# A change to a kernel

A Trainium2 kernel in raw Bass. Each change is traced through the code before it is run; then its result is given, and at the end why.

## The inputs

From the reference program:

~~~python
kernel_name = 'mk_seq_postln_d1_jaxref_r8_d91f28'
~~~

The reference program's inputs, by name, type and shape:

~~~text
L0_attn_x: float32 [8, 512, 256]
L0_attn_w_qkv: float32 [256, 768]
L0_attn_w_out: float32 [256, 256]
L0_ffn_gate_w: float32 [16, 256]
L0_ffn_gate_b: float32 [16]
L0_ffn_w1: float32 [16, 176, 256]
L0_ffn_b1: float32 [16, 176]
L0_ffn_w2: float32 [16, 256, 176]
L0_ffn_b2: float32 [16, 256]
L0_ffn_w3: float32 [16, 176, 256]
L0_ffn_b3: float32 [16, 176]
L0_ffn_ws1: float32 [352, 256]
L0_ffn_bs1: float32 [352]
L0_ffn_ws2: float32 [256, 352]
L0_ffn_bs2: float32 [256]
L0_ffn_ws3: float32 [352, 256]
L0_ffn_bs3: float32 [352]
~~~

## The kernel

This version passes the check below. Parts that the changes do not touch are left out, as marked.

~~~python
from contextlib import ExitStack
import numpy as np
import concourse.bass as bass
from concourse import mybir
P = 128
B, S, D = 8, 512, 256
HEADS, HD = 16, 16
E, H, HS, TOP_K = 16, 176, 352, 6
KD = D // P
QT = S // P
GH = 4
NG = HEADS // GH
# ... lines 13 to 17 left out
FILLS = 11
T_ALL = B * S
PAY = 276
ID_COL = D + E
CAP = T_ALL + P
UNUSED_ROW = E * CAP
BLOCKS = 208
UNROLL = 8
HK = H // 2
UP, W2_AT = 2 * H, 4 * H
W_COLS = W2_AT + 2 * D
W_E = 2 * W_COLS
BIAS_AT, BIAS_K, DOWN_K = 96, 98, 100
ST = 3
HALF = 2
HT_TOK = HALF * P
HALVES = T_ALL // HT_TOK
HC1 = 10
T1 = ST * HC1
T_SH = ST * HALVES
# ... lines 38 to 40 left out
TWO_ONES = float(np.array([0x3F803F80], np.uint32).view(np.float32)[0])
ABOVE_ALL = 3.3e38
PROB_FILLS = [(kt, (2 * pair + i,)) for kt in (0, 1) for pair in range(2) for i in range(2)] + [
# ... lines 44 to 50 stand in the diff
)
FILLS_OF_SUB = [
    [2, 1, 2, 2, 0, 2, 0, 2],
# ... lines 54 to 94 left out
QK = NEXT_BATCH[:4]
# ... lines 96 to 110 left out
EPILOGUE_AT = {2: ("t0", "t1"), 4: ("p0", "p1"), 6: ("x0", "x1"), 8: ("r",), 10: ("d",)}
NORMALIZE_TILE, SOFTMAX_TILE, STORE_X1_TILE, RANK_TILE = 5, 9, 8, 10
SCATTERS_UP_TO_INVERSE = 9
# ... lines 114 to 122 stand in the diff
SPLIT_FIRST_X1_AT = (3, 4)
CLEARED, CONSTS = 10, 15
GAP, GAP2 = 352, 3160
# ... lines 126 to 130 left out
def has(b, g, stage):
    first, last = isinstance(b, int) and b == 0, isinstance(b, int) and b == B - 1
# ... lines 133 to 138 left out
def fill_no(b, key):
    if isinstance(b, int) and b == 0:
        return fill_of(len(PROLOGUE) + MISC_FIRST.index(key) + 1)
    keys = list(MISC)
    if isinstance(b, int) and b == B - 1:
# ... lines 144 to 148 left out
assert len(MISC) % 2 == 0
def epilogue_fill(stage):
    return fill_of(FILLS_BEFORE_EPILOGUE + EPILOGUE.index(stage) + 1)
def postln_layer(nc, xT, x, wqk, wv, wo, gw, gb, ws, we, b13, b2s, out):
    fp32, f32r, bf16 = mybir.dt.float32, mybir.dt.float32r, mybir.dt.bfloat16
    i32, u32 = mybir.dt.int32, mybir.dt.uint32
# ... lines 155 to 161 stand in the diff
        return where.enter_context(nc.sbuf_tensor(name, shape, dt))
    def sa(name, shape, dt=fp32):
        return sb(name, shape, dt, phase_a)
    with ctx:
        x1_d = nc.dram_tensor("x1_d", (T_ALL + P, D), fp32).ap()
        z_d = nc.dram_tensor("z_d", (T_ALL + P, D), fp32).ap()
# ... lines 168 to 175 left out
        bias = sb("bias13", [P, 2, ST])
        b2_rows = sb("b2_rows", [P, D])
        select = sb("select", [P, P], f32r)
        row_mask = sb("row_mask", [P, 1])
# ... lines 180 to 184 left out
        combine = sb("combine", [P, UNROLL])
        tokens = sb("tokens", [P, UNROLL], u32)
# ... lines 187 to 198 left out
        values = [sa(f"values{n}", [P, QT, HEADS, 32]) for n in range(2)]
# ... lines 200 to 226 left out
        before = sa("before", [P, P], bf16)
# ... lines 228 to 248 left out
        index = [sa(f"index{n}", [P, QT * TOP_K], u32) for n in range(2)]
        raw0 = probs[0][:].rearrange("p h t -> p (h t)")
        wqk_raw, wv_raw, wo_raw = raw0[:, 0:1024], raw0[:, 1024:1536], raw0[:, 1536:2048]
        phase_a.close()
        w_raw = [sb(f"w_raw{n}", [P, W_COLS], where=phase_w) for n in range(2)]
        phase_w.close()
        xb_hi = [sb(f"xb_hi{n}", [P, KD, P], f32r) for n in range(2)]
        xb_lo = [sb(f"xb_lo{n}", [P, KD, P], f32r) for n in range(2)]
        hb = [sb(f"hb{n}", [P, H]) for n in range(2)]
# ... lines 258 to 263 stand in the diff
        X1T = [sb(f"x1T_{n}", [P, 2, KD, HT_TOK], f32r) for n in range(2)]
        w_shared = sb("ws_hi_lo", [P, ST, 2, 6, P], f32r)
        W = [w_shared[:, :, n] for n in range(2)]
        z_sb = [sb(f"z_sb{n}", [P, HALF, D], where=phase_z) for n in range(2)]
        x1T_raw = [sb(f"x1T_raw{n}", [P, KD, HT_TOK], where=phase_z) for n in range(2)]
        phase_z.close()
        y_sb = [sb(f"y_sb{n}", [P, D]) for n in range(4)]
        xb = [sb(f"xb{n}", [P, PAY]) for n in range(4)]
        w_all = sb("we_hi_lo", [P, E, 2, W_COLS], f32r, phase_b)
        w_flat = w_all[:].rearrange("p e n c -> p (e n c)")
        phase_b.close()
# ... lines 275 to 278 left out
        fin_mv = sb("fin_mv", [P, HALVES, HALF, 2])
        fin_var = sb("fin_var", [P, HALVES, HALF])
        fin_rstd = sb("fin_rstd", [P, HALVES, HALF])
# ... lines 282 to 288 stand in the diff
        PROLOGUE_BANKS = [psum[:, n, :] for n in (0, 1, 2, 3, 6, 7)]
        uv_ps = [psum[:, n, :] for n in range(2)]
        y_ps = [psum[:, 4 + n, :] for n in range(2)]
        xt_ps = [psum[:, n, :] for n in (2, 6)]
        ht_ps = [psum[:, n, :] for n in (3, 7)]
        tables_ps = psum[:, 3, :]
# ... lines 295 to 313 left out
        sm_free = sem("sm_free")
# ... lines 315 to 332 left out
        index_done = sem("index_done")
        scattered = [sem(f"scattered{n}") for n in range(2)]
        table_step = sem("table_step")
        pad_rows_done = sem("pad_rows_done")
        pad_stored = sem("pad_stored")
        blocks_full = sem("blocks_full")
        blocks_done = sem("blocks_done")
        tables_loaded = sem("tables_loaded")
# ... lines 341 to 344 left out
        small_loaded = sem("small_loaded")
        z_set = sem("z_set")
        wt_hi = sem("wt_hi")
# ... lines 348 to 353 stand in the diff
        uv_tile_full = sem("uv_tile_full")
        gated_done = sem("gated_done")
        hidden_done = sem("hidden_done")
        h_hi_done = sem("h_hi_done")
        h_lo_done = sem("h_lo_done")
        down_done = sem("down_done")
# ... lines 360 to 372 left out
        hb_ones = sem("hb_ones")
# ... lines 374 to 392 left out
        SCATTERS = QT * TOP_K
# ... lines 394 to 403 left out
        def split_x1_of(T):
            return T // ST + 1 if T % ST == 1 and T // ST + 1 < HALVES else None
        def tokens_of(rows, t):
            return rows[t * S:t * S + S].rearrange("(q p) d -> p q d", p=P)
        def settle(eng, passed):
            eng.sem_inc(passed, 1)
# ... lines 410 to 418 stand in the diff
            sp.dma_start(wqk_raw, wqk).then_inc(wqk_loaded, 16)
            sp.dma_start(xT_raw[:], xT[0]).then_inc(xT_loaded, 16)
            sp.dma_start(wv_raw, wv).then_inc(w_loaded, 16)
# ... lines 422 to 424 left out
            def load_stack(nb, par, n):
                dst, blocks = ((stack_q[par], Q_BLOCKS), (stack_k[par], K_BLOCKS))[n]
                bank, count = fill_no(nb - 1, key_of(QK[2 * n + 1]))
                for part, (ready, value) in enumerate(((misc_free[bank], count), (part_m_done, 4 * nb + 2 * n + 2),
# ... lines 429 to 439 left out
            def iteration(b, par):
                last = isinstance(b, int) and b == LAST
                first = isinstance(b, int) and b == 0
# ... lines 443 to 476 left out
            def load_w(i):
                if i >= 2:
                    sp.wait_ge(wt_lo, i - 1)
                if i < ST:
                    sp.dma_start(w_raw[i % 2][:, 0:6 * P], ws[i]).then_inc(wt_loaded[i % 2], 16)
                else:
                    sp.dma_start(w_raw[i % 2][:], we[W_ORDER[i - ST]]).then_inc(wt_loaded[i % 2], 16)
# ... lines 484 to 496 left out
            def store_pads():
                sp.wait_ge(pad_rows_done, 1)
                for e in range(0, E, 4):
# ... lines 500 to 502 left out
                    for r in rows:
                        sp.dma_start(xs_d[bass.ds(r, P), :], pad_block[:]).then_inc(pad_stored, 16)
            def load_tables():
                sp.wait_ge(blocks_done, 1)
                for q in range(4):
                    sp.dma_start(tables[0:1, q, :], table_rows[q:q + 1, :]).then_inc(tables_loaded, 16)
            def shared_tiles():
                for i in range(8, W_ON_SP):
# ... lines 511 to 516 stand in the diff
                    rows += nc.values_load_multi_w_load_instructions(
                        table[0:1, bass.ds(j0 + q, 4)], engines=[mybir.EngineType.SP], min_val=0,
                        max_val=UNUSED_ROW, skip_runtime_bounds_check_because="clamped to the unused row")[1]
                if first:
                    sp.wait_ge(pad_stored, 16 * (E + 1))
                    for n in range(2):
# ... lines 523 to 528 stand in the diff
                    sp.dma_start(xb[k % 4][:], xs_d[bass.ds(rows[k], P), :]).then_inc(xb_loaded[k % 4], 16)
            def load_final(i):
                rows = slice(i * HT_TOK, i * HT_TOK + HT_TOK)
                for dst, src in ((fin_x, x1_d), (fin_z, z_d)):
                    sp.dma_start(dst[i][:], src[rows].rearrange("(q p) d -> p q d", p=P)).then_inc(fin_loaded[i], 16)
# ... lines 534 to 541 left out
            for n, (dst, blocks) in enumerate(((stack_q[0], Q_BLOCKS), (stack_k[0], K_BLOCKS))):
                for bank in range(2):
                    sp.wait_ge(misc_free[bank], n + 1)
# ... lines 545 to 555 left out
            late = T_ALL + P - HC1 * HT_TOK
            sp.dma_start(z_d[HC1 * HT_TOK:T_ALL + P].rearrange("(q p) d -> p q d", p=P),
                         b2_rows[:].unsqueeze(1).to_broadcast([P, late // P, D])).then_inc(z_set, 16)
            sp.dma_start(x1_d[T_ALL:T_ALL + P], b2_rows[:]).then_inc(z_set, 16)
            sp.wait_ge(cleared, CLEARED)
            sp.wait_ge(consts, CONSTS)
            sp.dma_start(xs_d[UNUSED_ROW:UNUSED_ROW + P, :], pad_block[:]).then_inc(pad_stored, 16)
# ... lines 563 to 565 left out
            sp.wait_ge(tables_loaded, 64)
            by_blocks(sp, load_blocks)
            sp.wait_ge(y_full, BLOCKS)
            for hc in range(HC1 + 2, HALVES):
                load_x1T(hc)
            for n in range(2):
                sp.wait_ge(added[n], 16 * (BLOCKS // 2))
# ... lines 573 to 578 left out
        def _(pe):
            def fill(no, banks=shared):
                bank, count = no
                pe.wait_ge(misc_free[bank], count - 1)
                return banks[bank], misc_full[bank]
            def three_pass(dst, lhs, rhs):
                n = 0
                for k in range(KD):
                    for a, b in PARTS3:
                        last = nc.tensor.matmul(dst, lhs(a, k), rhs(b, k), start=n == 0, stop=n == 3 * KD - 1)
                        n += 1
# ... lines 590 to 598 stand in the diff
                    head = GH * g + h
                    dst = sm[bank][:, i * width:(i + 1) * width]
                    nc.tensor.matmul(dst, stack_q[par][0:STACK, head, qt * P:qt * P + P],
                                     stack_k[par][0:STACK, head, 0:width], start=True, stop=False)
                    last = nc.tensor.matmul(dst[:, width - P:width], ident_bf[:], causal[:], start=False, stop=True)
                last.then_inc(sm_full, 1)
            def scores(G, par, g, s):
                for f in PROB_FILLS_OF_SUB[s]:
                    kt, heads = PROB_FILLS[f]
                    n = SF * G + f
                    if not (isinstance(n, int) and n < ST_BANKS):
                        pe.wait_ge(exp_done, n - (ST_BANKS - 1))
                    width = S - kt * P
                    for i, h in enumerate(heads):
                        head = GH * g + h
                        last = nc.tensor.matmul(st[f % ST_BANKS][:, i * width:(i + 1) * width],
# ... lines 615 to 618 left out
            def attend(G, par, g, kt):
                if kt == 0 and not (isinstance(G, int) and G == 0):
                    pe.wait_ge(rows_used, G)
                pe.wait_ge(mask_done, 4 * G + (kt + 1))
                for j in range(GH):
                    last = nc.tensor.matmul(ov[32 * j:32 * j + 32, kt * P:S], values[par][:, kt, GH * g + j, :],
# ... lines 625 to 638 left out
            def transpose_max(misc, full, G, gpar):
                pe.wait_ge(sm_free, FILLS * G + FILLS)
# ... lines 641 to 647 left out
            def transpose_rows(misc, full, src, k):
                for qt in range(QT):
                    last = nc.tensor.transpose(misc[:, qt * P:qt * P + P], src[:, qt, k * P:k * P + P], ident[:])
# ... lines 651 to 681 left out
            def misc_stage(b, g, stage, bank, tp=0):
                misc, full = bank
# ... lines 684 to 703 left out
            def iteration(b, par):
                whole = isinstance(b, int)
# ... lines 706 to 737 left out
            for G in range(2):
                for f in range(FILLS):
                    scores_for_max(G, 0, G, f)
                    if (G, f) == (1, 1):
                        for bank in range(2):
                            pe.wait_ge(misc_free[bank], 3)
# ... lines 744 to 756 left out
            def shared_up(T):
                t, hc, n = T % ST, T // ST, T % 2
                if T < ST:
                    pe.wait_ge(wt_lo, t + 1)
                if t == 0:
                    pe.wait_ge(x1T_lo_done, hc + 1)
                if T in (T1, T1 + 1):
                    pe.wait_ge(hb_done, BLOCKS - 1 + T - T1)
                elif T >= 2:
                    pe.wait_ge(hidden_done, T - 1)
                src = X1T[hc % 2]
                for i in range(2):
                    last = three_pass(uv_ps[n][:, i * HT_TOK:(i + 1) * HT_TOK], lambda a, k: W[a][:, t, 2 * i + k, :],
                                      lambda b, k: src[:, b, k, :])
                last.then_inc(uv_tile_full, 1)
            def shared_down(T):
                t, hc, n = T % ST, T // ST, T % 2
                pe.wait_ge(h_lo_done, T + 1)
                if t == 0 and hc in (HC1, HC1 + 1):
                    pe.wait_ge(y_out, BLOCKS - 1 + hc - HC1)
                elif t == 0 and hc >= 2:
                    pe.wait_ge(z_done, hc - 1)
                for j in range(HALF):
                    for m, (a, b) in enumerate(PARTS3):
                        last = nc.tensor.matmul(
                            y_ps[hc % 2][:, j * D:j * D + D], (h_hi, h_lo)[a][n][:, j * P:j * P + P],
                            W[b][:, t, 4:6, :].rearrange("p d n -> p (d n)"),
                            start=t == 0 and j == 0 and m == 0, stop=t == ST - 1 and m == 2, skip_group_check=True)
                last.then_inc(down_done, 1)
# ... lines 786 to 797 left out
            def block_up(j0, k, at, first):
# ... lines 799 to 802 left out
                nc.tensor.matmul(uv, select[0:BIAS_K, :], w_flat[0:BIAS_K, bass.ds(at + W_COLS + W2_AT, UP)],
                                 start=True, stop=False)
                for d in range(KD):
                    for a, b in PARTS3:
                        last = nc.tensor.matmul(uv, (xb_hi, xb_lo)[a][k % 2][:, d, :],
                                                w_flat[:, bass.ds(at + b * W_COLS + d * UP, UP)], start=False,
# ... lines 809 to 818 left out
            def block_down(j0, k, at, early):
# ... lines 820 to 826 left out
                for d in range(KD):
                    for a, b in PARTS3:
                        rows = DOWN_K if (d, a, b) == (KD - 1, 0, 1) else HK
                        last = nc.tensor.matmul(y, (hb_hi, hb_lo)[a][k % 2][0:rows, d, :],
                                                w_flat[0:rows, bass.ds(at + b * W_COLS + W2_AT + d * D, D)],
# ... lines 832 to 834 left out
            def blocks(j0, first, last):
                ats = [] if first else [nc.snap(r, min_val=0, max_val=W_E * (E - 1)) for r in two_before]
                for q in range(0, UNROLL, 4):
                    ats += nc.values_load_multi_w_load_instructions(
                        offsets[0:1, bass.ds(j0 + q, 4)], engines=[mybir.EngineType.PE], min_val=0,
                        max_val=W_E * (E - 1), skip_runtime_bounds_check_because="an expert's number times a size")[1]
# ... lines 841 to 846 stand in the diff
                    if not (last and k >= UNROLL - 2):
                        x_rows(*moved(j0, k + 2))
                    if not (first and k < 2):
                        block_down(*moved(j0, k - 2), ats[k - 2] if k >= 2 else earlier[k], first)
                for r, at in zip(two_before, ats[UNROLL - 2:]):
                    nc.regs_mov(r, at)
            pe.wait_ge(exp_done, SF * NG * B)
            for T in range(T1):
# ... lines 855 to 859 left out
                    block_tables()
            shared_down(T1 - 2)
            shared_down(T1 - 1)
# ... lines 863 to 869 stand in the diff
            earlier = [nc.snap(r, min_val=0, max_val=W_E * (E - 1)) for r in two_before]
            end = BLOCKS - UNROLL
            shared_up(T1)
            block_hT(end, UNROLL - 1, False)
            block_down(end, UNROLL - 2, earlier[0], False)
            shared_up(T1 + 1)
            block_down(end, UNROLL - 1, earlier[1], False)
            for T in range(T1 + 2, T_SH):
# ... lines 878 to 882 left out
        def _(act):
            def copy(dst, src, scale=1.0):
                return nc.scalar.activation(dst, src, ACT.Copy, scale=scale)
            def probabilities(G, fills):
                for f in fills:
                    kt, heads = PROB_FILLS[f]
                    n, width = len(heads), S - kt * P
                    act.wait_ge(st_full, SF * G + (f + 1))
                    if not (isinstance(G, int) and G == 0):
                        act.wait_ge(pv_done, 4 * G + (kt - 3))
                    nc.scalar.activation(probs[kt][:, heads[0]:heads[0] + n, :],
                                         st[f % ST_BANKS][:, 0:n * width].rearrange("p (h t) -> p h t", h=n),
                                         ACT.Exp).then_inc(exp_done, 1)
            def split_w(i):
                e = W_ORDER[i - ST] if i >= ST else None
                if e == AFTER_SCORES:
                    act.wait_ge(st_full, SF * NG * B)
                if e == AFTER_ATTEND:
                    act.wait_ge(pv_done, 4 * NG * B)
# ... lines 902 to 916 stand in the diff
                else:
                    if i == ST:
                        act.wait_ge(mask_set, 3)
                    copy(w_all[:, e, 0, 0:W2_AT], w_raw[i % 2][:, 0:W2_AT])
                    copy(w_all[:, e, 0, W2_AT:W_COLS], w_raw[i % 2][:, W2_AT:W_COLS], row_mask[:, 0:1]).then_inc(
                        wt_hi, 1)
            def split_x(nb):
                act.wait_ge(xT_loaded, 16 * (nb + 1))
                copy(XT[0][:], xT_raw[:]).then_inc(xT_hi_done, 1)
            def transposed(misc, k):
                copy(t_hi[:, k, :], misc)
                return copy(t_raw[:, k, :], misc)
            def misc_stage(b, g, stage, no, misc=None):
# ... lines 930 to 932 left out
                bank, count = no
                act.wait_ge(misc_full[bank], count)
                if misc is None:
                    misc = shared[bank]
                if stage in QK:
# ... lines 938 to 940 left out
                    if tile == 0 and not (isinstance(b, int) and b == -1):
                        act.wait_ge(stack_loaded, 192 * (b + 1))
                    if not (isinstance(m, int) and m < 2):
                        act.wait_ge(part_l_done, m - 1)
                    copy(parts[tile // 2][0][:, tile % 2, :], misc, scale)
                    copy(rest[:, tile % 2, :], misc, scale).then_inc(misc_free[bank], 1)
                elif stage[0] == "v":
                    f = int(stage[1])
                    dst = values[(b + 1) % 2 if isinstance(b, int) else g][:, 2 * f:2 * f + 2, :, 0:HD]
                    copy(dst, misc.rearrange("p (q h d) -> p q h d", q=2, h=HEADS)).then_inc(misc_free[bank], 1)
                elif stage == "m":
                    G = 4 * b + (g + 1)
                    if not (isinstance(G, int) and G == 0):
                        act.wait_ge(shift_step, 3 * G)
                    if not (isinstance(G, int) and G < 2):
                        act.wait_ge(shift_loaded, 48 * (G - 1))
                    copy(shift_parts[(g + 1) % 2][0][:], misc[0:E, 0:P], -1.0)
                    copy(shift[:], misc[0:E, 0:P], -1.0).then_inc(misc_free[bank], 1)
                elif stage[0] == "t":
# ... lines 960 to 962 left out
                    transposed(misc, k).then_inc(misc_free[bank], 1)
                elif stage[0] == "x":
                    k = int(stage[1])
                    act.wait_ge(t_lo_done, 4 * t + (k + 1))
                    transposed(misc, k).then_inc(misc_free[bank], 1)
            def middle_part(nb, tile):
                act.wait_ge(rest_done, 4 * nb + (tile + 1))
                copy(parts[tile // 2][1][:, tile % 2, :], rest[:, tile % 2, :]).then_inc(part_m_done, 1)
            def read_attn(G):
                act.wait_ge(pv_done, 4 * G + 4)
                if not (isinstance(G, int) and G == 0):
                    act.wait_ge(recip_done, G)
                copy(attn_T[:], ov).then_inc(attn_T_done, 1)
# ... lines 976 to 978 left out
            def split_x1(hc):
                src, loaded, value = raw_x1T(hc)
                act.wait_ge(loaded, value)
                if hc >= 2 and hc != HC1 + 1:
                    act.wait_ge(uv_tile_full, ST * (hc - 1))
                copy(X1T[hc % 2][:, 0], src[:]).then_inc(x1T_hi_done, 1)
            def iteration(b, par):
                whole = isinstance(b, int)
                for g in range(NG):
                    G = 4 * b + g
                    for s in range(SUBS):
# ... lines 990 to 1001 left out
                        if whole and b == LAST and (g, s) in FIRST_W_AT:
                            split_w(FIRST_W_AT[g, s])
# ... lines 1004 to 1007 left out
            copy(WQK[0][:].rearrange("p k t m -> p (k t m)"), wqk_raw).then_inc(w_hi_done, 1)
            split_x(0)
            act.wait_ge(w_loaded, 32)
            copy(WV[0][:].rearrange("p k n -> p (k n)"), wv_raw).then_inc(w_hi_done, 1)
            copy(WO[0][:].rearrange("p k n -> p (k n)"), wo_raw).then_inc(w_hi_done, 1)
            act.wait_ge(gw_loaded, 32)
            copy(GW[:, :, 0:E], gw_raw[:]).then_inc(w_hi_done, 1)
# ... lines 1015 to 1027 left out
            def silu(T):
# ... lines 1029 to 1032 left out
                nc.scalar.activation(hidden[n][:], uv_ps[n][:, 0:HT_TOK], ACT.Silu,
                                     bias=bias[:, 0, T % ST:T % ST + 1]).then_inc(gated_done, 1)
            def high(T):
                act.wait_ge(hidden_done, T + 1)
                if T >= 2:
                    act.wait_ge(down_done, T - 1)
                copy(h_hi[T % 2][:], hidden[T % 2][:]).then_inc(h_hi_done, 1)
            def high_x(j0, k, early):
# ... lines 1041 to 1043 left out
                copy(xb_hi[k % 2][:], xt_ps[k % 2][:, 0:D].rearrange("p (d t) -> p d t", d=KD)).then_inc(x_hi_done, 1)
            def high_h(j0, k, early):
# ... lines 1046 to 1050 left out
                copy(hb_hi[k % 2][0:HK], ht_ps[k % 2][0:HK, 0:D].rearrange("p (d t) -> p d t", d=KD)).then_inc(
# ... lines 1052 to 1057 left out
            def weigh(j0, k, early):
# ... lines 1059 to 1061 left out
                    act.wait_ge(added[k % 2], 8 * j0 + 16 * (k // 2 - 1))
                elif k == 0:
                    for n in range(2):
# ... lines 1065 to 1070 stand in the diff
                        high_h(*moved(j0, k - 2), first)
                    if not (first and k < 3):
                        weigh(*moved(j0, k - 3), first)
# ... lines 1074 to 1079 stand in the diff
                for q in range(HALF):
                    last = nc.scalar.activation(fin_x[i][:, q, :], fin_x[i][:, q, :], ACT.Identity,
                                                bias=fin_shift[:, m, q:q + 1], scale=fin_rstd[:, m, q:q + 1])
                last.then_inc(fin_done, 1)
            act.wait_ge(small_loaded, 32)
            def load_x1T(hc):
# ... lines 1086 to 1088 left out
                if hc == HC1 + 1:
                    act.wait_ge(uv_tile_full, T1)
                act.dma_start(buf[:], x1T_of(hc)).then_inc(loaded, 16)
            def load_w(i):
                act.wait_ge(wt_lo, i - 1)
                act.dma_start(w_raw[i % 2][:], we[W_ORDER[i - ST]]).then_inc(wt_loaded[i % 2], 16)
# ... lines 1095 to 1102 left out
            for T in range(T1):
# ... lines 1104 to 1108 left out
                if T % ST == ST - 1 and T // ST + 3 < HC1 + 1:
                    load_x1T(T // ST + 3)
# ... lines 1111 to 1114 left out
                if T in W_ITEM_AT:
                    split_w(W_ITEM_AT[T])
                if T in W_LOAD_AT:
                    load_w(W_LOAD_AT[T])
                epilogue(T)
                if T >= 6 and T % ST == 0:
                    store_z((T - 6) // ST)
                if T == T1 - 1:
                    load_x1T(HC1 + 1)
                if T == STORE_X1_TILE:
# ... lines 1125 to 1139 stand in the diff
            silu(T1 + 1)
            high(T1)
            split_x1(HC1 + 1)
            weigh(end, UNROLL - 1, False)
            for T in range(T1 + 2, T_SH):
# ... lines 1145 to 1154 left out
        def _(dve):
            def split_w(i):
                dve.wait_ge(wt_hi, i + 1)
                if i < ST:
                    nc.vector.tensor_tensor(W[1][:, i],
                                            w_raw[i % 2][:, 0:6 * P].rearrange("p (s n) -> p s n", s=6),
                                            W[0][:, i].bitcast(fp32), ALU.subtract).then_inc(wt_lo, 1)
                else:
                    e = W_ORDER[i - ST]
                    nc.vector.tensor_tensor(w_all[:, e, 1, :], w_raw[i % 2][:], w_all[:, e, 0, :].bitcast(fp32),
                                            ALU.subtract).then_inc(wt_lo, 1)
            def low_x1(hc):
                src = raw_x1T(hc)[0]
                dve.wait_ge(x1T_hi_done, hc + 1)
                nc.vector.tensor_tensor(X1T[hc % 2][:, 1], src[:], X1T[hc % 2][:, 0].bitcast(fp32),
                                        ALU.subtract).then_inc(x1T_lo_done, 1)
            def maxima(G, g, f, gpar):
# ... lines 1172 to 1178 stand in the diff
                for qt in (2 * f, 2 * f + 1):
                    last = nc.vector.bn_stats(stats[:, qt, :], src[:, qt, 0:D])
                last.then_inc(step, 1)
# ... lines 1182 to 1186 left out
            def normalize(buf, done, tiles=range(QT)):
                for qt in tiles:
                    last = nc.vector.tensor_scalar(buf[:, qt, 0:D], buf[:, qt, 0:D], mean_var[:, qt, 0:1],
                                                   rstd[:, qt:qt + 1], ALU.subtract, ALU.mult)
                last.then_inc(done, 1)
            def misc_stage(b, tp, stage, no):
                t = b - 1
                if stage[0] == "p":
                    f = int(stage[1])
                    bank, count = no
                    dve.wait_ge(misc_full[bank], count)
                    if f == 0:
                        dve.wait_ge(xres_loaded, 16 * (t + 1))
                        if not (isinstance(t, int) and t < 2):
                            dve.wait_ge(scattered[tp], (t - tp) * (8 * SCATTERS))
                    nc.vector.tensor_tensor(x1p[tp][:, 2 * f:2 * f + 2, 0:D],
                                            banks_of(b)[bank].rearrange("p (q d) -> p q d", q=2),
                                            x_res[:, 2 * f:2 * f + 2, :], ALU.add).then_inc(misc_free[bank], 1)
# ... lines 1205 to 1207 left out
            def banks_of(b):
                return shared_late if isinstance(b, int) and b == B else shared
            def rest_of(nb, tile, no):
                dve.wait_ge(misc_free[no[0]], no[1])
                nc.vector.tensor_tensor(rest[:, tile % 2, :], rest[:, tile % 2, :],
                                        parts[tile // 2][0][:, tile % 2, :], ALU.subtract).then_inc(rest_done, 1)
            def low_x_of(nb):
                dve.wait_ge(xT_hi_done, nb + 1)
                nc.vector.tensor_tensor(XT[1][:], xT_raw[:], XT[0][:].bitcast(fp32), ALU.subtract).then_inc(
                    xT_lo_done, 1)
            def split_shift(G, gpar, no, step):
                high, mid, low = shift_parts[gpar]
                if step == 0:
                    dve.wait_ge(misc_free[no[0]], no[1])
                    nc.vector.tensor_tensor(shift_rest[:], shift[:], high[:], ALU.subtract).then_inc(shift_step, 1)
# ... lines 1223 to 1225 left out
                else:
                    dve.wait_ge(shift_step, 3 * G + 2)
                    nc.vector.tensor_tensor(low[:], shift_rest[:], mid[:], ALU.subtract).then_inc(shift_step, 1)
# ... lines 1229 to 1239 left out
            def route(t, tp, no, part):
# ... lines 1241 to 1248 left out
                elif part == 1:
# ... lines 1250 to 1252 left out
                    nc.vector.tensor_tensor(logits[:], logits[:], top[:].unsqueeze(2).to_broadcast([P, QT, E]),
                                            ALU.subtract).then_inc(router_step, 1)
# ... lines 1255 to 1272 left out
                else:
# ... lines 1274 to 1279 left out
                    if not (isinstance(t, int) and t < 2):
# ... lines 1281 to 1286 left out
            def rank(t, tp, no):
                bank, count = no
                full = banks_of(t + 1)[bank]
                dve.wait_ge(misc_full[bank], count)
# ... lines 1291 to 1293 left out
                nc.vector.tensor_tensor(carry[:], full[:, QT * E:QT * E + E], carry[:], ALU.add).then_inc(
                    misc_free[bank], 1)
# ... lines 1296 to 1302 left out
                nc.vector.tensor_scalar(index[tp][:].rearrange("p (q k) -> p q k", q=QT), top_place[:, :, 0:TOP_K],
                                        1.0, None, ALU.subtract).then_inc(index_done, 1)
            def expert_rows(no):
                dve.wait_ge(misc_free[no[0]], no[1])
                nc.vector.tensor_scalar(pad_rows[:], carry[0:1, :], 1.0, None, ALU.subtract).then_inc(pad_rows_done, 1)
                nc.vector.tensor_tensor(full_steps[:], carry[:].unsqueeze(2).to_broadcast([P, E, T_ALL // P]), step[:],
# ... lines 1309 to 1335 left out
            def block_tables():
                dve.wait_ge(blocks_full, 1)
                nc.vector.tensor_copy(table_rows[:], tables_ps[0:4, 0:P])
                nc.vector.tensor_copy(block_e[:], tables_ps[:, P:3 * P]).then_inc(blocks_done, 1)
            def iteration(b, par):
                whole = isinstance(b, int)
                for g in range(NG):
                    G = 4 * b + g
                    for s in range(SUBS):
# ... lines 1345 to 1372 left out
                        if whole and b == LAST and (g, s) in FIRST_W_AT:
                            split_w(FIRST_W_AT[g, s])
# ... lines 1375 to 1422 left out
            for n, ((hi, lo), raw, names) in enumerate(
# ... lines 1424 to 1426 left out
                nc.vector.tensor_tensor(lo[:].rearrange(names), raw, hi[:].bitcast(fp32).rearrange(names),
                                        ALU.subtract).then_inc(w_lo_done, 1)
                if n == 0:
                    dve.wait_ge(xT_hi_done, 1)
                    nc.vector.tensor_tensor(XT[1][:], xT_raw[:], XT[0][:].bitcast(fp32), ALU.subtract).then_inc(
                        xT_lo_done, 1)
            dve.wait_ge(w_hi_done, 4)
            nc.vector.tensor_tensor(GW[:, :, E:2 * E], gw_raw[:], GW[:, :, 0:E].bitcast(fp32),
                                    ALU.subtract).then_inc(w_lo_done, 1)
# ... lines 1436 to 1442 left out
            nc.vector.tensor_tensor(row_mask[:], scan_ones[:, 0:1], ident[:, BIAS_AT + 1:BIAS_AT + 2],
                                    ALU.subtract).then_inc(mask_set, 1)
            dve.wait_ge(mask_set, 2)
            nc.vector.tensor_tensor(row_mask[:], row_mask[:], ident[:, BIAS_AT + 3:BIAS_AT + 4],
                                    ALU.subtract).then_inc(mask_set, 1)
            ones(1)
            for G in range(2):
                for f in range(FILLS):
# ... lines 1451 to 1455 left out
            def hide(T):
                n = T % 2
                dve.wait_ge(gated_done, T + 1)
                nc.vector.scalar_tensor_tensor(hidden[n][:], uv_ps[n][:, HT_TOK:2 * HT_TOK],
                                               bias[:, 1, T % ST:T % ST + 1], hidden[n][:], ALU.add,
                                               ALU.mult).then_inc(hidden_done, 1)
            def low(T):
                dve.wait_ge(h_hi_done, T + 1)
                nc.vector.tensor_tensor(h_lo[T % 2][:], hidden[T % 2][:], h_hi[T % 2][:].bitcast(fp32),
                                        ALU.subtract).then_inc(h_lo_done, 1)
            def shared_out(hc):
                dve.wait_ge(down_done, ST * (hc + 1))
# ... lines 1468 to 1471 left out
            def low_x(j0, k, early):
                dve.wait_ge(x_hi_done, j0 + (k + 1))
                nc.vector.tensor_tensor(xb_lo[k % 2][:], xt_ps[k % 2][:, 0:D].rearrange("p (d t) -> p d t", d=KD),
                                        xb_hi[k % 2][:].bitcast(fp32), ALU.subtract).then_inc(x_lo_done, 1)
            def low_h(j0, k):
                dve.wait_ge(hb_hi_done, j0 + (k + 1))
                nc.vector.tensor_tensor(hb_lo[k % 2][0:HK], ht_ps[k % 2][0:HK, 0:D].rearrange("p (d t) -> p d t", d=KD),
                                        hb_hi[k % 2][0:HK].bitcast(fp32), ALU.subtract).then_inc(hb_lo_done, 1)
# ... lines 1480 to 1483 left out
                nc.vector.tensor_copy(tokens[:, k:k + 1], xb[k % 4][:, ID_COL:ID_COL + 1].bitcast(u32)).then_inc(
                    xb_used, 1)
            def block_hide(j0, k):
# ... lines 1487 to 1492 stand in the diff
                        low_h(*moved(j0, k - 2))
                    if not (last and k == UNROLL - 1):
# ... lines 1495 to 1500 stand in the diff
                if i >= HC1:
                    dve.wait_ge(down_done, ST * (i + 1))
                    nc.vector.tensor_tensor(fin_x[i][:], y_ps[i % 2].rearrange("p (q d) -> p q d", q=HALF), fin_x[i][:],
# ... lines 1504 to 1513 left out
                if m % 2:
                    two = slice(m - 1, m + 1)
# ... lines 1516 to 1518 left out
            def final_shift(k):
                two = slice(2 * k, 2 * k + 2)
# ... lines 1521 to 1523 left out
            def low_t(stage):
                no, k = epilogue_fill(stage), int(stage[1])
                dve.wait_ge(misc_free[no[0]], no[1])
                nc.vector.tensor_tensor(t_lo[:, k, :], t_raw[:, k, :], t_hi[:, k, :].bitcast(fp32),
                                        ALU.subtract).then_inc(t_lo_done, 1)
            for T in range(T1):
# ... lines 1530 to 1537 left out
                if T in W_ITEM_AT:
                    split_w(W_ITEM_AT[T])
                if T >= 5 and (T - 5) % ST == 0:
                    shared_out((T - 5) // ST)
# ... lines 1542 to 1549 stand in the diff
            end = BLOCKS - UNROLL
            low_h(end, UNROLL - 2)
            hide(T1)
            low_h(end, UNROLL - 1)
            hide(T1 + 1)
            low(T1)
            low_x1(HC1 + 1)
            for T in range(T1 + 2, FINAL_FROM + HALVES):
# ... lines 1558 to 1570 left out
        def _(pool):
# ... lines 1572 to 1577 left out
            def split_x(nb):
                pool.wait_ge(xT_hi_done, nb + 1)
                nc.gpsimd.tensor_tensor(XT[1][:], xT_raw[:], XT[0][:].bitcast(fp32), ALU.subtract).then_inc(
                    xT_lo_done, 1)
            def misc_stage(b, g, stage, no):
                t = b - 1
                if stage[0] in "tx":
                    k = int(stage[1])
                    pool.wait_ge(misc_free[no[0]], no[1])
                    nc.gpsimd.tensor_tensor(t_lo[:, k, :], t_raw[:, k, :], t_hi[:, k, :].bitcast(fp32),
                                            ALU.subtract).then_inc(t_lo_done, 1)
            def last_part(nb, tile):
                part, half = parts[tile // 2], tile % 2
                pool.wait_ge(part_m_done, 4 * nb + (tile + 1))
                nc.gpsimd.tensor_tensor(part[2][:, half, :], rest[:, half, :], part[1][:, half, :],
                                        ALU.subtract).then_inc(part_l_done, 1)
            def inverse_std(ready, step, c):
                tiles = slice(0, QT)
# ... lines 1596 to 1602 left out
            def iteration(b, par):
                whole = isinstance(b, int)
# ... lines 1605 to 1621 left out
            def scatter(t, tp, n):
                if n == 0:
                    pool.wait_ge(index_done, t + 1)
                    settle(pool, passed_pool)
                nc.gpsimd.indirect_dma_start(
                    out=xs_d[:, :], out_offset=bass.IndirectOffsetOnAxis(ap=index[tp][:, n:n + 1], axis=0),
                    in_=x1p[tp][:, n // TOP_K, :], in_offset=None).then_inc(scattered[tp], 16)
# ... lines 1629 to 1632 left out
            for n in range(2):
                nc.gpsimd.memset(values[n][:, :, :, HD:32], 0.0).then_inc(cleared, 1)
# ... lines 1635 to 1644 left out
            for n in range(2):
                nc.gpsimd.memset(values[n][:, :, :, HD:HD + 1], 1.0).then_inc(consts, 1)
            nc.gpsimd.affine_select(out=before[:], in_=before[:], pattern=[[1, P]], compare_op=ALU.is_gt, fill=0.0,
                                    base=0, channel_multiplier=-1).then_inc(consts, 1)
            nc.gpsimd.iota(pad_block[:, ID_COL:ID_COL + 1].bitcast(i32), pattern=[[1, 1]], base=T_ALL,
# ... lines 1650 to 1655 left out
            nc.gpsimd.iota(step[:], pattern=[[CAP, E], [P, T_ALL // P]], base=1, channel_multiplier=0,
# ... lines 1657 to 1665 left out
                iteration(b, b % 2)
            def low(T):
                pool.wait_ge(h_hi_done, T + 1)
# ... lines 1669 to 1675 stand in the diff
                for n in range(2):
                    ones_at = hb_hi[n][BIAS_AT:P, KD - 1, :]
                    nc.gpsimd.affine_select(out=ones_at, in_=ones_at.bitcast(fp32), pattern=[[0, P]],
# ... lines 1679 to 1694 left out
            def blocks(j0, first, last):
                for k in range(UNROLL):
# ... lines 1697 to 1701 left out
            for n in range(SCATTERS):
# ... lines 1703 to 1705 left out
            for n in range(SCATTERS):
# ... lines 1707 to 1709 left out
            def final_inverse(k):
                two = slice(2 * k, 2 * k + 2)
# ... lines 1712 to 1727 left out
def laid_out(i):
# ... lines 1729 to 1733 left out
    ws = np.zeros((ST, P, 6, P), np.float32)
    b13 = np.zeros((P, 2, ST), np.float32)
    padded = np.zeros((ST * P, D), np.float32)
    for n, (w, bias) in enumerate((("L0_ffn_ws1", "L0_ffn_bs1"), ("L0_ffn_ws3", "L0_ffn_bs3"))):
        padded[0:HS] = f[w]
        ws[:, :, 2 * n:2 * n + 2, :] = padded.reshape(ST, P, KD, P).transpose(0, 3, 2, 1)
        column = np.zeros(ST * P, np.float32)
        column[0:HS] = f[bias]
        b13[:, n, :] = column.reshape(ST, P).T
    padded[0:HS] = f["L0_ffn_ws2"].T
    ws[:, :, 4:6, :] = padded.reshape(ST, P, KD, P)
    we = np.zeros((E, P, W_COLS), np.float32)
    for n, name in enumerate(("L0_ffn_w1", "L0_ffn_w3")):
        w = f[name].transpose(0, 2, 1).reshape(E, KD, P, H)
        for k in range(KD):
            we[:, :, k * UP + n * H:k * UP + n * H + H] = w[:, k]
    w2 = f["L0_ffn_w2"].transpose(0, 2, 1).reshape(E, KD, HK, D)
    for k in range(KD):
        we[:, 0:HK, W2_AT + k * D:W2_AT + k * D + D] = w2[:, k]
    for row in range(2):
        we[:, BIAS_AT + row, W2_AT:W2_AT + H] = f["L0_ffn_b1"]
        we[:, BIAS_AT + row, W2_AT + H:W2_AT + UP] = f["L0_ffn_b3"]
        we[:, BIAS_AT + 2 + row, W2_AT + D:W_COLS] = f["L0_ffn_b2"]
    return {
# ... lines 1758 to 1765 left out
        "we": we,
# ... lines 1767 to 1782 left out
~~~

## The check

Each version is built for the chip and then run in the instruction-level simulator with its race detector on. The run must end, and the outputs must be finite and agree with the reference within bounds. A version can fail by a data race, a semaphore race, a deadlock, NaN or inf, wrong values, a read of memory that it has not written, or a refusal by the build. The simulator fills memory that was never written with NaN and refuses most reads of bytes that still belong to an earlier tile. The race detector takes semaphore waits and drains, with what follows from them, as order. Queue order serves between TensorE's matmuls and transposes, except in the row-tile case below; on another engine it does not order a compute instruction's write after an earlier compute instruction's read, whatever the distance. It also counts as data races, when nothing orders them, two engines on one PSUM bank and 32-partition quadrant, reads included; two matmuls from different row tiles of one tiling mode into one bank and quadrant; and two Pool instructions in which different Q7 cores both read or both write the same 16 partitions, the cores being counted from each operand's start partition. A wait on an engine's compute instruction covers its earlier compute instructions. Most reads of SBUF or PSUM bytes last written under another tensor's name are refused, padding included.

## Change 1, to the kernel above

~~~diff
--- before.py
+++ after.py
@@ -44,7 +44,7 @@
     (kt, (2 * pair, 2 * pair + 1)) for kt in (2, 3) for pair in range(2)]
 PROB_FILLS_OF_SUB = [(0, 1), (2, 3), (4, 5), (6, 7), (8,), (9,), (10,), (11,)]
 SF = len(PROB_FILLS)
-ST_BANKS = 3
+ST_BANKS, SM_BANKS = 2, 3
 assert SF % ST_BANKS == 0
 SCORE_FILLS = (
     [(3, (h,)) for h in range(4)] + [(2, (h,)) for h in range(4)] + [(1, (0, 1)), (1, (2, 3)), (0, (0, 1, 2, 3))]
@@ -114,9 +114,15 @@
 TABLE_TILES = (11, 12, 14)
 W_ITEMS = ST + E
 W_ORDER = (0, 1, 14, 2, 3, 4, 5, 6, 7, 8, 9, 10, 11, 12, 13, 15)
-W_ITEM_AT = {2: 6, 3: 7, 4: 8, 6: 9, 8: 10, 11: 11, 12: 12, 14: 13, 16: 14, 17: 15, 19: 16, 22: 17}
-W_LOAD_AT = {12: 13, 13: 14, 15: 15, 17: 16, 18: 17, 20: 18}
-W_IN_TILES, W_ON_SP = max(W_ITEM_AT.values()) + 1, min(W_LOAD_AT.values())
+W_ITEM_AT = {2: 6, 4: 7, 6: 8, 9: 9, 12: 10, 14: 11, 16: 12, 18: 13, 20: 14}
+W_LOAD_AT = {13: 12, 15: 13, 17: 14}
+W_FRONT, W_ON_SP = max(W_ITEM_AT.values()) + 1, min(W_LOAD_AT.values())
+LATE_W = W_ITEMS - W_FRONT
+LATE_TURNS = 2
+LATE_W_AT = {4 * m + 2 + half: (m, half) for m in range(LATE_W) for half in range(2)}
+LATE_LOAD_AT = {4 * m + 4: m for m in range(LATE_W)}
+LATE_CHECK = 4
+assert all((e - (E - TOP_K)) * T_ALL >= P * UNROLL * (LATE_TURNS + 1) for e in W_ORDER[W_FRONT - ST:])
 AFTER_SCORES, AFTER_ATTEND, AFTER_ROUTER, AFTER_RANK, AFTER_TABLES, AFTER_SCATTER = 2, 5, 9, 12, 13, 15
 FINAL_ORDER = (10, 0, 1, 11, 2, 3, 12, 4, 5, 13, 6, 7, 14, 8, 9, 15)
 FINAL_FROM = DVE_LOW_UP_TO = T1 + 6
@@ -155,7 +161,7 @@
     ALU, ACT, AX = mybir.AluOpType, mybir.ActivationFunctionType, mybir.AxisListType
     ctx = ExitStack()
     phase_a = ExitStack()
-    phase_b, phase_w, phase_z = ExitStack(), ExitStack(), ExitStack()
+    phase_b, phase_w, phase_z, phase_l = ExitStack(), ExitStack(), ExitStack(), ExitStack()
     def sem(name):
         return ctx.enter_context(nc.semaphore(name))
     def sb(name, shape, dt=fp32, where=ctx):
@@ -258,6 +264,8 @@
         hb_hi = [sb(f"hb_hi{n}", [P, KD, P], f32r) for n in range(2)]
         hb_lo = [sb(f"hb_lo{n}", [P, KD, P], f32r) for n in range(2)]
         sb("raw_end", [P, 2 * W_COLS - 4 * KD * P * 2 - 2 * H])
+        late_raw = sb("late_raw", [P, W_COLS], where=phase_l)
+        phase_l.close()
         hidden = [sb(f"hidden{n}", [P, HT_TOK]) for n in range(2)]
         h_hi = [sb(f"h_hi{n}", [P, HT_TOK], f32r) for n in range(2)]
         h_lo = [sb(f"h_lo{n}", [P, HT_TOK], f32r) for n in range(2)]
@@ -282,7 +290,7 @@
         fin_shift = sb("fin_shift", [P, HALVES, HALF])
         psum = ctx.enter_context(nc.psum_tensor("psum", [P, 8, S], fp32))
         st = [psum[:, n, :] for n in range(ST_BANKS)]
-        sm = [psum[:, 4 + n, :] for n in range(2)]
+        sm = [psum[:, n, :] for n in (2, 4, 5)]
         ov = psum[:, 6, :]
         shared = [psum[:, n, :] for n in (3, 7)]
         shared_late = [psum[:, n, :] for n in (6, 7)]
@@ -348,6 +356,9 @@
         mask_set = sem("mask_set")
         wt_lo = sem("wt_lo")
         x1T_loaded = [sem(f"x1T_loaded{n}") for n in range(2)]
+        late_w_loaded = sem("late_w_loaded")
+        late_w_hi = sem("late_w_hi")
+        late_w_lo = sem("late_w_lo")
         x1T_hi_done = sem("x1T_hi_done")
         x1T_lo_done = sem("x1T_lo_done")
         late_loaded = [sem(f"late_loaded{n}") for n in range(len(x1T_late))]
@@ -410,9 +421,10 @@
         def moved(j0, k):
             return j0 + (k // UNROLL) * UNROLL, k % UNROLL
         def by_blocks(eng, body):
-            body(0, True, False)
-            with eng.Fori(0, BLOCKS // UNROLL - 2) as turn:
-                body(UNROLL * turn + UNROLL, False, False)
+            for turn in range(LATE_TURNS):
+                body(UNROLL * turn, turn == 0, False)
+            with eng.Fori(0, BLOCKS // UNROLL - LATE_TURNS - 1) as turn:
+                body(UNROLL * turn + LATE_TURNS * UNROLL, False, False)
             body(BLOCKS - UNROLL, False, True)
         @block.sync
         def _(sp):
@@ -511,6 +523,12 @@
                     load_w(i)
                 store_pads()
                 load_tables()
+            def load_late_w(m):
+                if m == 0:
+                    sp.wait_ge(down_done, T1)
+                else:
+                    sp.wait_ge(late_w_lo, 2 * m)
+                sp.dma_start(late_raw[:], we[W_ORDER[W_FRONT - ST + m]]).then_inc(late_w_loaded, 16)
             def load_blocks(j0, first, last):
                 rows = []
                 for q in range(0, UNROLL, 4):
@@ -523,6 +541,8 @@
                         sp.wait_ge(scattered[n], 16 * SCATTERS * (B // 2))
                     sp.wait_ge(x1T_lo_done, HC1 + 1)
                 for k in range(UNROLL):
+                    if isinstance(j0, int) and j0 + k in LATE_LOAD_AT:
+                        load_late_w(LATE_LOAD_AT[j0 + k])
                     if not (first and k < 4):
                         sp.wait_ge(xt_full, j0 + (k - 3))
                         sp.wait_ge(xb_used, j0 + (k - 3))
@@ -590,9 +610,9 @@
                 return last
             def scores_for_max(G, par, g, f):
                 n = FILLS * G + f
-                bank = (g + f) % 2
-                if not (isinstance(n, int) and n < 2):
-                    pe.wait_ge(sm_free, n - 1)
+                bank = n % SM_BANKS
+                if n >= SM_BANKS:
+                    pe.wait_ge(sm_free, n - (SM_BANKS - 1))
                 qt, heads = SCORE_FILLS[f]
                 width = P * (qt + 1)
                 for i, h in enumerate(heads):
@@ -841,6 +861,8 @@
                 if not first:
                     earlier, ats = ats[:2], ats[2:]
                 for k in range(UNROLL):
+                    if not isinstance(j0, int) and k == LATE_CHECK:
+                        pe.wait_ge(late_w_lo, 2 * LATE_W)
                     block_up(j0, k, ats[k], first)
                     if not (first and k < 1):
                         block_hT(*moved(j0, k - 1), first)
@@ -863,7 +885,7 @@
             offsets = tables[:, 2:4, :].rearrange("o q j -> o (q j)")
             two_before = [nc.alloc_registers(f"two_before{n}", engines=[mybir.EngineType.PE]) for n in range(2)]
             pe.wait_ge(tables_loaded, 64)
-            pe.wait_ge(wt_lo, W_ITEMS)
+            pe.wait_ge(wt_lo, W_FRONT)
             for k in range(2):
                 x_rows(0, k)
             by_blocks(pe, blocks)
@@ -902,15 +924,6 @@
                 if e == AFTER_ROUTER:
                     act.wait_ge(router_step, STEPS_R * B)
                     act.wait_ge(x1_stored, STORED * (B + 1))
-                if e == AFTER_RANK:
-                    act.wait_ge(index_done, B)
-                if e == AFTER_TABLES:
-                    act.wait_ge(blocks_done, 1)
-                    act.wait_ge(pad_stored, 16 * (E + 1))
-                    act.wait_ge(tables_loaded, 64)
-                if e == AFTER_SCATTER:
-                    for n in range(2):
-                        act.wait_ge(scattered[n], 16 * SCATTERS * (B // 2))
                 act.wait_ge(wt_loaded[i % 2], 16 * (i // 2 + 1))
                 if i < ST:
                     copy(W[0][:, i], w_raw[i % 2][:, 0:6 * P].rearrange("p (s n) -> p s n", s=6)).then_inc(wt_hi, 1)
@@ -1065,6 +1078,23 @@
                         act.wait_ge(z_stored[n], 16 * (HC1 // 2))
                 nc.scalar.activation(y_sb[k % 4][:], y_ps[k % 2][:, 0:D], ACT.Copy,
                                      scale=combine[:, k:k + 1]).then_inc(y_out, 1)
+            def split_late_w(m, half):
+                e = W_ORDER[W_FRONT - ST + m]
+                if half == 0:
+                    if e == AFTER_RANK:
+                        act.wait_ge(index_done, B)
+                    if e == AFTER_TABLES:
+                        act.wait_ge(blocks_done, 1)
+                        act.wait_ge(pad_stored, 16 * (E + 1))
+                        act.wait_ge(tables_loaded, 64)
+                    if e == AFTER_SCATTER:
+                        for n in range(2):
+                            act.wait_ge(scattered[n], 16 * SCATTERS * (B // 2))
+                    act.wait_ge(late_w_loaded, 16 * (m + 1))
+                    copy(w_all[:, e, 0, 0:W2_AT], late_raw[:, 0:W2_AT]).then_inc(late_w_hi, 1)
+                else:
+                    copy(w_all[:, e, 0, W2_AT:W_COLS], late_raw[:, W2_AT:W_COLS], row_mask[:, 0:1]).then_inc(
+                        late_w_hi, 1)
             def blocks(j0, first, last):
                 for k in range(UNROLL):
                     if not (first and k < 2):
@@ -1074,6 +1104,8 @@
                     if not (last and k == UNROLL - 1):
                         high_x(*moved(j0, k + 1), first)
                     block_silu(j0, k, first)
+                    if isinstance(j0, int) and j0 + k in LATE_W_AT:
+                        split_late_w(*LATE_W_AT[j0 + k])
             def normalized(m):
                 i = FINAL_ORDER[m]
                 act.wait_ge(fin_shift_done, m // 2 + 1)
@@ -1125,15 +1157,14 @@
                     store_x1(LAST, LAST % 2)
             high(T1 - 1)
             store_z(HC1 - 2)
-            for i in range(W_IN_TILES, W_ITEMS):
-                split_w(i)
             store_z(HC1 - 1)
-            act.wait_ge(wt_lo, W_ITEMS)
+            act.wait_ge(wt_lo, W_FRONT)
             high_x(0, 0, True)
             by_blocks(act, blocks)
             end = BLOCKS - UNROLL
             high_h(end, UNROLL - 2, False)
             weigh(end, UNROLL - 3, False)
+            act.wait_ge(late_w_lo, 2 * LATE_W)
             silu(T1)
             high_h(end, UNROLL - 1, False)
             weigh(end, UNROLL - 2, False)
@@ -1172,7 +1203,7 @@
                 qt, heads = SCORE_FILLS[f]
                 width, n = P * (qt + 1), len(heads)
                 dve.wait_ge(sm_full, FILLS * G + (f + 1))
-                src = sm[(g + f) % 2][:, 0:n * width].rearrange("p (h k) -> p h k", h=n)
+                src = sm[(FILLS * G + f) % SM_BANKS][:, 0:n * width].rearrange("p (h k) -> p h k", h=n)
                 nc.vector.reduce_max(rowmax[gpar][:, heads[0]:heads[0] + n, qt], src, AX.X).then_inc(
                     sm_free, 1)
             def layer_norm_stats(src, f, step, base):
@@ -1487,6 +1518,12 @@
                 dve.wait_ge(silu_done, j0 + (k + 1))
                 nc.vector.tensor_tensor(hb[k % 2][:], uv_ps[k % 2][:, H:2 * H], hb[k % 2][:], ALU.mult).then_inc(
                     hb_done, 1)
+            def split_late_w(m, half):
+                e = W_ORDER[W_FRONT - ST + m]
+                cols = slice(W2_AT * half, W_COLS if half else W2_AT)
+                dve.wait_ge(late_w_hi, 2 * m + half + 1)
+                nc.vector.tensor_tensor(w_all[:, e, 1, cols], late_raw[:, cols], w_all[:, e, 0, cols].bitcast(fp32),
+                                        ALU.subtract).then_inc(late_w_lo, 1)
             def blocks(j0, first, last):
                 for k in range(UNROLL):
                     if not (first and k < 2):
@@ -1495,6 +1532,8 @@
                         low_x(*moved(j0, k + 1), first)
                         weights_of(*moved(j0, k + 1))
                     block_hide(j0, k)
+                    if isinstance(j0, int) and j0 + k in LATE_W_AT:
+                        split_late_w(*LATE_W_AT[j0 + k])
             def final_stats(m):
                 i = FINAL_ORDER[m]
                 dve.wait_ge(fin_sum, m + 1)
@@ -1542,8 +1581,6 @@
                 epilogue(T)
             low(T1 - 1)
             shared_out(HC1 - 1)
-            for i in range(W_IN_TILES, W_ITEMS):
-                split_w(i)
             low_x(0, 0, True)
             weights_of(0, 0)
             by_blocks(dve, blocks)
@@ -1669,7 +1706,7 @@
                 nc.gpsimd.tensor_tensor(h_lo[T % 2][:], hidden[T % 2][:], h_hi[T % 2][:].bitcast(fp32),
                                         ALU.subtract).then_inc(h_lo_done, 1)
             def bias_rows():
-                pool.wait_ge(wt_lo, W_ITEMS)
+                pool.wait_ge(wt_lo, W_FRONT)
                 for n in range(2):
                     nc.gpsimd.memset(hb_hi[n][P // 2:P, KD - 1, :].bitcast(fp32), 0.0).then_inc(cleared, 1)
                 pool.wait_ge(cleared, CLEARED + 2)
~~~

### Trace

1. Hunks in order.
- Constants: `ST_BANKS, SM_BANKS = 2, 3`.
- Weight schedule: new `W_ITEM_AT` and `W_LOAD_AT`, `W_FRONT`, `LATE_W`, `LATE_TURNS = 2`, `LATE_W_AT`, `LATE_LOAD_AT`, `LATE_CHECK`, and an assert.
- SBUF: `phase_l` and `late_raw` `[P, W_COLS]`, closed at once, so `hidden`, `h_hi`, `h_lo` overlay it.
- PSUM: `sm` on banks 2, 4, 5 and `st` on banks 0, 1.
- Semaphores `late_w_loaded`, `late_w_hi`, `late_w_lo`.
- `by_blocks`: two Python turns, then a shorter loop.
- SP: `load_late_w`, called in `load_blocks`.
- PE: `scores_for_max` bank and wait, the `LATE_CHECK` wait, `wt_lo` threshold `W_FRONT`.
- ACT: waits move from `split_w` to `split_late_w`; the call in `blocks`; the trailing loop goes; a wait before `silu(T1)`.
- DVE: bank index in `maxima`, `split_late_w`, its call, the trailing loop goes.
- Pool: `bias_rows` threshold.

2. `st` with two banks: fill n writes `st[f % 2]`. SF is 12, so f % 2 equals n % 2. The wait is `exp_done >= n - 1`, which covers fill n-2, the bank's last reader. ACT reads `st[f % ST_BANKS]`, the same bank. Could the tighter wait deadlock? Within sub-step 1, fill 2 now needs exp of fill 0, while fill 3 of the same call already needed that. Fill 1 now needs the previous group's fill 11 rather than 10. ACT's order of calls is in left-out lines, so this stays unproved.

3. `sm` with three banks: bank `n % 3`, wait `sm_free >= n - 2`, which covers the maxima of n-3. n = 3 waits for 1 and n = 4 for 2. DVE reads `sm[(FILLS * G + f) % SM_BANKS]`, the same n. Both need an integer G. The Pool line `iteration(b, b % 2)` points to Python loops; the PE loop header is left out.

4. Does the first `sm` fill (bank 2) meet a prologue reader of bank 2? `PROLOGUE_BANKS` puts the third fill there. If its order is q0, q1, k0, k1, SP waits `misc_free[bank], n + 1` for both banks, so 2 before the K stack is loaded, and ACT's last PSUM copy raises `misc_free`. The score matmul needs that stack. The order closes as far as printed lines reach. At the other end, `xt_ps` reuses bank 2, and `transpose_max` has `pe.wait_ge(sm_free, FILLS * G + FILLS)`, so every maximum has been read.

5. Front items: `W_ITEM_AT` ends at item 14, so W_FRONT = 15, and LATE_W = 19 - 15 = 4. `W_LOAD_AT` is {13: 12, 15: 13, 17: 14}. Load 12 waits `wt_lo >= 11`, met by item 10 at tile 12. Load 13 needs item 11 (tile 14), and load 14 needs item 12 (tile 16). No cycle here. The late experts are `W_ORDER[12:]` = 11, 12, 13, 15. Expert 9 stays in front with its `AFTER_ROUTER` waits; the waits for 12, 13 and 15 move into `split_late_w`.

6. Assert: for e = 11, (11 - 10) * 4096 = 4096 >= 128 * 8 * 3 = 3072. If blocks run in expert order, blocks 0 to 23 belong to experts below 11. The PE check at block 20 comes before that border.

7. `late_raw` is 1216 * 4 = 4864 bytes. It lies over `hidden` (2048), `h_hi` (2048) and 768 bytes of `h_lo[0]`. The first load waits `down_done >= T1` = 30, and each `shared_down` waits `h_lo_done`, so reads of `hidden` and h parts are over. Later tiles start after `act.wait_ge(late_w_lo, 2 * LATE_W)` on ACT before `silu(T1)`. The overlay is ordered.

8. `by_blocks`: turns 0 and 1 give j0 = 0 and 8 as integers. The loop has 26 - 3 = 23 turns from j0 = 16 to 192, symbolic. The tail has j0 = 200. Blocks covered: 16 + 184 + 8 = 208.

9. `LATE_W_AT` keys: m = 0 at blocks 2, 3; m = 1 at 6, 7; m = 2 at 10, 11; m = 3 at 14, 15. All lie in the integer turns, so ACT and DVE reach all eight halves.

10. `LATE_LOAD_AT = {4 * m + 4: m ...}` has keys 4, 8, 12, 16. The test is `isinstance(j0, int) and j0 + k in LATE_LOAD_AT`. Integer values of j0 + k are 0 to 15 and 200 to 207. Does anything issue key 16? At block 16, j0 is `UNROLL * turn + 16` inside `Fori`, so `isinstance` is false. The printed SP lines after `by_blocks(sp, load_blocks)` are the `y_full` wait, `load_x1T` and the `added` waits. The load for m = 3 is never issued.

11. Earlier loads: m = 0 is issued before SP's block-4 waits, once `down_done` is 30. m = 1 at key 8 waits `late_w_lo >= 2`, from DVE at block 3; SP also passed `xt_full >= 4` at k = 7, which PE gives through its two-ahead `x_rows`. ACT's block 6 can therefore be served. m = 2 at key 12 waits `late_w_lo >= 4` (DVE block 7) and follows SP's `xt_full >= 8`, met before ACT's block 10. These three proceed, and `late_w_loaded` reaches 48.

12. At block 14 ACT runs `split_late_w(3, 0)`: expert 15, then `act.wait_ge(late_w_loaded, 16 * (m + 1))`, which is 64. The only incrementer is `load_late_w`, called three times, total 48. ACT stops. DVE stops at `dve.wait_ge(late_w_hi, 7)`, since `late_w_hi` stays at 6. PE soon lacks the ACT and DVE results of blocks 14 and 15; even without that, its `late_w_lo >= 8` in the loop would hold it at 6. SP then stalls on `xb_used`. Nothing else raises these counts.

13. Pool `bias_rows` needs `wt_lo >= 15`, reached by item 14. No new hazard there.

14. Weighing: step 12 is certain on every schedule. Steps 2 to 4 keep small risks that would strike earlier but depend on left-out lines. The forecast is a hang at block 14, with ACT waiting for a fourth late weight load that SP does not issue.

Verdict before the run: it deadlocks (chance of passing: 3 in 100).

### Result

The version failed with a data race.

~~~text
RaceCondition: Serialization hazard (Pool instruction with Q7 core 6 reading SBUF partitions 96-111 then Pool instruction with Q7 core 0 reading SBUF partitions 96-111): the earlier instruction completes at semaphore $141 >= 1536 and engine Pool has only waited for $141 >= 1152 when the current instruction issues; two Q7 cores both reading, or both writing, the same 16 SBUF partitions at the same time can corrupt data and hang the Pool engine (seen on trn2 hardware). Make the Pool engine wait for the earlier instruction's completion before it issues the current one.
Earlier instruction:
I-15055 :  PL DMACopy out=[dt.float32@xs_d_set:[[276, 67712], [1, 276]]] in=[dt.float32@x1p0_set+828:[[1104, 128], [1, 276]], dt.uint32@index0_set+23:[[24, 128], [1, 1]], R[Pool_last_index_15053]] queue=qPoolDynamic mode=Copy oob_is_err=True cce_op=AluOpType.bypass single_packet=False ant_dge_precooked=False  update:S[scattered0]+=16
Current instruction:
I-15134 :  PL TensorScalarAffineSelect out=[dt.float32r@hb_hi0_set+24704:[[256, 32], [1, 128]]] in=[R[Pool_val_1065353216_15135], dt.float32@hb_hi0_set+24704:[[256, 32], [1, 128]]] base=1 pattern=[[0, 128]] channel_multiplier=-1 compare_op=AluOpType.is_ge fill_value=nan  update:S[hb_ones]++1
~~~

## Trying a fix

Pool's last scatter from `x1p0` with `index0` (column 23) raises semaphore $141, `scattered0`, to 16 * 24 * 4 = 1536; Pool has waited for 1152. In `bias_rows`, `affine_select` starts at partition 96, so its core 0 reads partitions 96-111, which core 6 read for the scatter. Previously `pool.wait_ge(wt_lo, W_ITEMS)` included expert 15, whose ACT split waited for both `scattered` semaphores. `W_FRONT` excludes it, so step 13 is wrong. Pool needs both waits itself; a late split would come too late for the blocks. They cannot wait on an unissued scatter: the old threshold already needed every scatter. Trace steps 10 and 12 also hold: key 16 of `LATE_LOAD_AT` is never issued. Keys 4m+3 put all four loads in the integer turns.

~~~diff
--- before.py
+++ after.py
@@ -121,5 +121,5 @@
 LATE_TURNS = 2
 LATE_W_AT = {4 * m + 2 + half: (m, half) for m in range(LATE_W) for half in range(2)}
-LATE_LOAD_AT = {4 * m + 4: m for m in range(LATE_W)}
+LATE_LOAD_AT = {4 * m + 3: m for m in range(LATE_W)}
 LATE_CHECK = 4
 assert all((e - (E - TOP_K)) * T_ALL >= P * UNROLL * (LATE_TURNS + 1) for e in W_ORDER[W_FRONT - ST:])
@@ -1709,4 +1709,6 @@
                 pool.wait_ge(wt_lo, W_FRONT)
                 for n in range(2):
+                    pool.wait_ge(scattered[n], 16 * SCATTERS * (B // 2))
+                for n in range(2):
                     nc.gpsimd.memset(hb_hi[n][P // 2:P, KD - 1, :].bitcast(fp32), 0.0).then_inc(cleared, 1)
                 pool.wait_ge(cleared, CLEARED + 2)
~~~

Both waits take the final count 1536, so every scatter ends before `affine_select`. Loads now stand at keys 3, 7, 11 and 15. Load m waits for DVE's block 4m-1, which needs no row block from 4m+3 on, and ACT wants it at block 4m+2; `late_w_loaded` reaches 64 and `late_w_lo` 8. The remaining risk is another order that the old `wt_lo` wait gave through left-out lines, or a hazard over `late_raw` not yet reached. Chance of passing: 77 in 100.

The patched version passed the check.

The pass confirms that the race is gone and that the run ends. The patch cures the fault and keeps the split schedule. Its waits also hold back the two memsets, as the old threshold did. Neither hunk was tested alone, and the patched version was not run on a chip. "Load m waits for DVE's block 4m-1" is false for m = 0, which waits for `down_done >= T1`.

## Why change 1 failed

When two Pool instructions let different Q7 cores, counted from each operand's start partition, both read or both write the same 16 partitions, the later one needs a wait that covers the earlier one's completion, or an explicit drain. The Trainium skill's GPSIMD page agrees that consecutive Pool instructions are no barrier between cores. Before the change, expert 15's ACT waits on `scattered`, carried through `wt_hi` and `wt_lo`, gave that order. On trn2 the overlap can corrupt data or hang Pool.

The trace in hindsight. Step 13 is the false step behind the race: "Pool `bias_rows` needs `wt_lo >= 15`, reached by item 14. No new hazard there." It asked only whether the count arrives, not what the old count of 19 had carried. Step 5 had even noted that expert 15's waits moved into `split_late_w`. Following `scattered` from `scatter` to ACT's removed wait, then to `wt_lo` and Pool, would have shown the loss; `BIAS_AT = 96` gives the shifted start partition.

Step 14 ranked the hang first. The detector reported the race in `bias_rows` before any stall.

The hang of steps 10 to 12 follows from the printed code, but no run showed it. Step 9's "ACT and DVE reach all eight halves" holds only for the calls that the build emits: by step 12 both engines would stop in the seventh half. The patched version lacks its cause: the keys of `LATE_LOAD_AT` are 3, 7, 11 and 15. Before key 15 SP has waited for `xt_full >= 11` and `xb_used >= 11`, and the load itself waits for `late_w_lo >= 6`, all reachable before ACT's block 14.

To carry over. When a change lowers a semaphore threshold or moves the work behind it, list every engine that waits on that semaphore and what the old value implied, including completion of Pool's own scatters before a Pool instruction whose start partition makes other cores read, or write, the same partitions.
